# A change to a kernel

A Trainium2 kernel in raw Bass. Each change is traced through the code before it is run; then its result is given, and at the end why.

## The inputs

From the reference program:

~~~python
kernel_name = 'mk_gnn_preln_d2_gnn_r16_14cde9'
~~~

The reference program's inputs, by name, type and shape:

~~~text
x: float32 [3125, 256]
src: int32 [103125]
dst: int32 [103125]
edge_type_16: int32 [103125]
L0_gnn_W1: float32 [256, 256]
L0_gnn_b1: float32 [256]
L0_gnn_W2: float32 [256, 256]
L0_gnn_b2: float32 [256]
L0_gnn_W3: float32 [256, 256]
L0_gnn_b3: float32 [256]
L1_gnn_relvectors: float32 [16, 256]
L1_gnn_w_ih: float32 [768, 256]
L1_gnn_w_hh: float32 [768, 256]
L1_gnn_b_ih: float32 [768]
L1_gnn_b_hh: float32 [768]
~~~

## The kernel

This version passes the check below. Parts that the changes do not touch are left out, as marked.

~~~python
from contextlib import ExitStack
import concourse.bass as bass
from concourse import mybir
ALU = mybir.AluOpType
ACT = mybir.ActivationFunctionType
AX_X = mybir.AxisListType.X
F32, F16, I32 = mybir.dt.float32, mybir.dt.float16, mybir.dt.int32
RMAX = bass.bass_isa.ReduceOp.max
P = 128
EPS = 1e-5
BANK = 512
QUARTERS = 4
SUPER = QUARTERS * P
WINDOW = 20
SPAN = 7
BATCH = 2
PAIRS_KEPT = 3
REL_ROW = 64
PACK, PACK_BITS = 5, 6
STEP_LEAST, STEP_MOST = 2, 5
OFFSET_LOADS, LAST_WORDS_AT = (11, 18, 12), 4
RING = 4
REL_BANK, OUT_BANK = 4, 5
GROUP = 4
REL_STAGES = 4
EARLY = 21
SETTLE_FIRST, SETTLE_ODD, SETTLE_STEP = 11, 8, 17
OUT_SLOTS = 3
BEATS = 4
AGG_RING = 3
LOADS = 4
class Count:
    def __init__(self, sem, by=1):
        self.sem, self.by, self.n = sem, by, 0
    def up(self):
        self.n += self.by
        return self.sem, self.by
    @property
    def now(self):
        return self.sem, self.n
def program(nc, x, src, dst, rel, convs, relvec, w_ih_t, w_hh_t, b_ih, b_hh, x1_dram, table_dram, out):
    N, D = x.shape
    E = src.shape[0]
    R = relvec.shape[0]
    T = -(-N // P)
    TAIL = N - (T - 1) * P
    NS = -(-E // SUPER)
    Q = -(-NS // P)
    FULL = E // SUPER
    LEFT = E - FULL * SUPER
    KEYS = T * WINDOW
    OFFSETS = -(-NS // PACK)
    PAIRS = (NS + 1) // 2
    CW = (N + WINDOW) // 2 * 2
    HALVES = D // P
    G = 3 * D
    CHUNK = BANK
    NC = -(-N // CHUNK)
    IOTA = T * SPAN
    LAST_FULL = -(-LEFT // P)
# ... lines 61 to 63 left out
    SETTLES = EARLY + EARLY % 2
    SP, PE, DVE, ACTE, POOL = nc.sync, nc.tensor, nc.vector, nc.scalar, nc.gpsimd
    def rows(t):
        return P if t < T - 1 else TAIL
    with ExitStack() as ctx:
        def sb(name, shape, dt):
            return ctx.enter_context(nc.sbuf_tensor(name, shape, dt))
        def sem(name):
            return ctx.enter_context(nc.semaphore(name))
# ... lines 73 to 98 left out
        ps = ctx.enter_context(nc.psum_tensor("ps", [P, 8, BANK], F32))
        flat = count[:, :, :].rearrange("p t c -> p (t c)")
        at = [0]
        def early(n, dt=F32):
            words = flat[:, at[0]:at[0] + 2 * n]
            at[0] += 2 * n
            return words.bitcast(dt)
# ... lines 106 to 128 left out
        ASIDE = CW // 2 - CW // 2 % 2 - 68
        def aside(t, n, first=0):
            return count[:, t, ASIDE + first:ASIDE + first + n]
        ASIDES = 1 + 30 * (WINDOW - 1)
        EACH = QUARTERS * NS
# ... lines 134 to 147 left out
        COUNT_ROWS = 32 + WINDOW
# ... lines 149 to 155 left out
        def piece(of, n, dt=F16):
            size = n if dt == F16 else 2 * n
            words = of[:, at_piece[0]:at_piece[0] + size]
            at_piece[0] += size
            return words if dt == F16 else words.bitcast(dt)
# ... lines 161 to 168 left out
        carry_hot = [piece(flat_b, T * 2).rearrange("p (k i) -> p k i", i=2) for _ in range(PAIRS_KEPT)]
        rel_stage = [piece(flat_b, GROUP * WINDOW)[0:GROUP * WINDOW, :] for _ in range(REL_STAGES)]
        low_hot = [piece(flat_b, QUARTERS * P * 2).rearrange("p (j k i) -> p j k i", j=QUARTERS, i=2) for _ in range(PAIRS_KEPT)]
        assert at_piece[0] <= T * 2 * D
        GROUPS = -(-NS // GROUP)
        SQUARE = GROUP * WINDOW
        at_piece[0] = 0
        rel_rank_hot = [piece(params[:, :].bitcast(F16), 2 * QUARTERS * SQUARE).rearrange("p (n m k i) -> p n m k i", n=2 * QUARTERS, m=GROUP // 2, i=2)
                        for _ in range(2)]
        assert R <= WINDOW and SQUARE <= P
        def group_rows(g, n):
            return rel_rank_hot[g % 2][:, n, :, :, :]
        CHAPTER = 3
        CHAPTERS = -(-GROUPS // CHAPTER)
        rel_dram = x1_dram.rearrange("n d -> (n d)").bitcast(F16)[0:GROUPS * SQUARE * SQUARE].rearrange("(g r k) -> g r k", r=SQUARE, k=SQUARE)
        rel_rows = slice(REL_ROW, REL_ROW + R)
        chapter_counts = [node_a[rel_rows, T - 1, a, 0:CHAPTER * SQUARE].rearrange("p (g b k) -> p g b k", b=GROUP, k=WINDOW) for a in range(2)]
        at_piece[0] = 0
        w_ih_sb, w_hh_sb = (piece(flat_a, HALVES * G, F32).rearrange("p (f g) -> p f g", f=HALVES) for _ in range(2))
        bias_rz, bias_rz2 = piece(flat_a, 2 * D, F32), piece(flat_a, 2 * D, F32)
        bias_in, bias_hn = piece(flat_a, D, F32), piece(flat_a, D, F32)
        h_t = [piece(flat_a, HALVES * P, F32).rearrange("p (f n) -> p f n", f=HALVES) for _ in range(2)]
        gate_rz = [piece(flat_a, 2 * D, F32), bias_rz2]
        x1_tile = [xt[0][:, :], xt[1][:, :], piece(flat_a, D, F32)]
        h_tile = [scaled[0][:, :], scaled[1][:, :], piece(flat_a, D, F32)]
        AHEAD = len(x1_tile)
        H_BANK, RZ_BANK, N_BANK = 3, (4, 5), (6, 7)
        assert at_piece[0] <= T * 2 * D
        pads_set = sem("pads_set")
        starts_in, nexts_in, src_in, dst_in, types_in, asked_in = (
            sem(n) for n in ("starts_in", "nexts_in", "src_in", "dst_in", "types_in", "asked_in"))
        limits_set, firsts_negated, words_made, words_turned, offsets_made = (sem(n) for n in (
            "limits_set", "firsts_negated", "words_made", "words_turned", "offsets_made"))
        XG = (T - 1) // 6
        assert (T - 1) % 6 == 0
        x_in = [sem(f"x_in{g}") for g in range(XG + 1)]
        w_in = [sem(f"w{i}_in") for i in range(3)]
        biases_in = sem("biases_in")
        iotas_made, ident_zeroed, ident_made, ident16_made = (sem(n) for n in ("iotas_made", "ident_zeroed", "ident_made", "ident16_made"))
        low_split, rows_cast, keys_made = sem("low_split"), sem("rows_cast"), sem("keys_made")
        verdict_summed, rows_turned, keys_out, judged, verdict_in = (
            sem(n) for n in ("verdict_summed", "rows_turned", "keys_out", "judged", "verdict_in"))
        dve_seq, act_seq = Count(sem("dve_seq")), Count(sem("act_seq"))
        root_due, root_done = Count(sem("root_due")), Count(sem("root_done"))
        whole = (Q - 1) * P
        rest = FULL - whole
        PADS = 5 + QUARTERS
        def spread(v):
            return v.rearrange("(p d) -> p d", p=1).to_broadcast([P, v.shape[0]])
        def load_rows(engine, row, of, got):
            engine.dma_start(row[:, 0:Q - 1, :], of[0:whole * SUPER].rearrange("(q p e) -> p q e", p=P, e=SUPER)).then_inc(got, 16)
            engine.wait_ge(pads_set, PADS)
            for r0, r1 in ((0, rest // 16 * 16), (rest // 16 * 16, rest)):
                engine.dma_start(row[r0:r1, Q - 1, :], of[(whole + r0) * SUPER:(whole + r1) * SUPER].rearrange("(p e) -> p e", e=SUPER)).then_inc(got, 16)
            engine.dma_start(row[rest:rest + 1, Q - 1, 0:LEFT], of[FULL * SUPER:E].rearrange("(p e) -> p e", p=1)).then_inc(got, 16)
        def prepare_sp():
            load_rows(SP, src_row, src, src_in)
            load_rows(SP, dst_row, dst, dst_in)
            over = LAST_FULL * P - LEFT
            SP.dma_start(dst_row[rest:rest + 1, Q - 1, LEFT:LEFT + over], dst[E - over:E].rearrange("(p e) -> p e", p=1)).then_inc(dst_in, 16)
            SP.wait_ge(types_in, 64)
            for g in range(XG):
                SP.dma_start(h1[:, g * 6:g * 6 + 6, :],
                             x[g * 6 * P:(g * 6 + 6) * P, :].rearrange("(t p) d -> p t d", p=P)).then_inc(x_in[g], 16)
            SP.dma_start(h1[0:TAIL, T - 1, :], x[(T - 1) * P:N, :]).then_inc(x_in[XG], 16)
        def load_params_sp():
            for i in range(2):
                SP.dma_start(weight[i], convs[i][0].rearrange("(f p) d -> p f d", p=P)).then_inc(w_in[i], 16)
            for i in range(3):
                SP.dma_start(bias[i], spread(convs[i][1])).then_inc(biases_in, 16)
        def prepare_pool():
            POOL.wait_ge(ident_zeroed, 1)
            POOL.affine_select(out=ident[:, :], in_=ident[:, :], compare_op=ALU.not_equal, fill=1.0,
                               base=0, pattern=[[-1, P]], channel_multiplier=1).then_inc(ident_made, 1)
            POOL.iota(iota_i[:, :], pattern=[[1, IOTA], [0, 2]], base=0, channel_multiplier=0).then_inc(iotas_made, 1)
            POOL.iota(steps_w, pattern=[[0, Q], [1, WINDOW]], base=0, channel_multiplier=0).then_inc(iotas_made, 1)
        def prepare_act():
# ... lines 246 to 265 left out
            ACTE.activation(rel_r, rel_row, ACT.Copy).then_inc(rows_cast, 1)
            for bank, k in enumerate((rank_k, rel_k, key_k, carry_k)):
                turned_out(bank + 1, k)
        def turned_out(bank, k):
            ACTE.wait_ge(rows_turned, bank + 1)
            rows_of = ps[:, bank, :].bitcast(F16).rearrange("p (j s) -> p j s", j=QUARTERS)[:, :, 0:NS]
            ACTE.activation(k, rows_of[:, 0, :] if k is carry_k else rows_of, ACT.Copy).then_inc(keys_out, 1)
        def settled(u):
            return SETTLE_FIRST + SETTLE_STEP * (u // 2) + SETTLE_ODD * (u % 2)
        assert all(settled(u) * N > (u + 1) * P * FULL for u in range(SETTLES)) and settled(SETTLES - 1) < NS
        def prepare_dve():
# ... lines 277 to 280 left out
            DVE.memset(ident[:, :], 0.0).then_inc(ident_zeroed, 1)
            for r, limit in enumerate((SPAN - 1, 0, -1)):
                DVE.memset(limits[:, r, :], float(limit)).then_inc(limits_set, 1)
            DVE.wait_ge(limits_set, 3)
# ... lines 285 to 324 left out
            def most(j):
                DVE.wait_ge(*dve_seq.now)
                DVE.scalar_tensor_tensor(out=origin[:, :, j], in0=origin[:, :, j - 1], scalar=float(STEP_MOST),
                                         in1=dst_row[:, :, j * P] if j < QUARTERS - 1 else last_origin,
                                         op0=ALU.add, op1=ALU.min).then_inc(*dve_seq.up())
            def least(j):
                DVE.wait_ge(*dve_seq.now)
                DVE.scalar_tensor_tensor(out=origin[:, :, j], in0=origin[:, :, j - 1], scalar=float(STEP_LEAST), in1=origin[:, :, j],
                                         op0=ALU.add, op1=ALU.max).then_inc(*dve_seq.up())
            def key_and_node(q):
                DVE.scalar_tensor_tensor(out=key_f[:, q, :], in0=high_row[:, q, :], scalar=float(SPAN), in1=dst_row[:, q, :],
                                         op0=ALU.mult, op1=ALU.add).then_inc(*dve_seq.up())
# ... lines 337 to 396 left out
        def load_offsets(nth):
            first, n = sum(OFFSET_LOADS[:nth]), OFFSET_LOADS[nth]
            return nc.values_load_multi_w_load_instructions(
                offsets[:, first:first + n], engines=[mybir.EngineType.PE], min_val=0, max_val=(1 << PACK * PACK_BITS) - 1,
                skip_runtime_bounds_check_because="each step was cut to its two bits")[1]
        def span_of(s, j):
            if j == 0:
                return slice(0, SPAN)
            word, at_bit = offset_words[s // PACK], s % PACK * PACK_BITS
            steps = (word >> at_bit) & 3
            for before in range(1, j):
                steps = steps + ((word >> (at_bit + 2 * before)) & 3)
            return bass.ds(nc.s_assert_within(steps + STEP_LEAST * j, 0, WINDOW - SPAN,
                                              skip_runtime_bounds_check_because="origins are at most WINDOW - SPAN behind the first node"), SPAN)
        def prepare_pe():
            PE.wait_ge(ident16_made, 1)
            for bank, (row, ready, n) in enumerate(((low_r, rows_cast, 1), (rank_r, rows_cast, 1 + Q), (rel_r, rows_cast, 2 + Q),
                                                    (key_r, keys_made, 3), (carry_r, keys_made, 3))):
                PE.wait_ge(ready, n)
# ... lines 416 to 434 left out
        def inverse_root_act(src_ap, tmp):
            ACTE.wait_ge(root_due.sem, root_done.n + 1)
            ACTE.activation(tmp[0], src_ap, ACT.Sqrt).then_inc(*root_done.up())
        def inverse_root_dve(src_ap, dst_ap, tmp, nth):
            DVE.wait_ge(root_done.sem, nth)
            DVE.reciprocal(tmp[1], tmp[0]).then_inc(*dve_seq.up())
            DVE.wait_ge(*dve_seq.now)
            DVE.tensor_tensor(tmp[2], tmp[1], tmp[1], ALU.mult).then_inc(*dve_seq.up())
            DVE.wait_ge(*dve_seq.now)
            DVE.tensor_tensor(tmp[2], tmp[2], src_ap, ALU.mult).then_inc(*dve_seq.up())
            DVE.wait_ge(*dve_seq.now)
            DVE.tensor_scalar(tmp[2], tmp[2], -0.5, 1.5, ALU.mult, ALU.add).then_inc(*dve_seq.up())
            DVE.wait_ge(*dve_seq.now)
            DVE.tensor_tensor(dst_ap, tmp[1], tmp[2], ALU.mult).then_inc(*dve_seq.up())
            DVE.wait_ge(*dve_seq.now)
        x_stats, x_summed = sem("x_stats"), sem("x_summed")
        def x_stats_dve(t):
            m = rows(t)
            DVE.wait_ge(x_in[t // 6 if t < T - 1 else XG], 16)
            DVE.bn_stats(x_raw[0:m, t, :], h1[0:m, t, :]).then_inc(x_stats, 1)
        def x_sums_dve(first, end):
            DVE.wait_ge(x_stats, end)
            DVE.scalar_tensor_tensor(out=moments[:, first:end, 0], in0=x_raw[:, first:end, 1], scalar=-1.0, in1=x_raw[:, first:end, 4],
                                     op0=ALU.mult, op1=ALU.subtract).then_inc(x_summed, 1)
        def x_variance_dve():
            DVE.wait_ge(x_stats, T)
            half = D // 2
            DVE.tensor_tensor(newt[:, 0, :], x_raw[:, :, 1], x_raw[:, :, 4], ALU.subtract).then_inc(*dve_seq.up())
            DVE.tensor_tensor(newt[:, 1, :], x_raw[:, :, 2], x_raw[:, :, 5], ALU.add).then_inc(*dve_seq.up())
            DVE.wait_ge(*dve_seq.now)
            DVE.tensor_tensor(newt[:, 0, :], newt[:, 0, :], newt[:, 0, :], ALU.mult).then_inc(*dve_seq.up())
            DVE.wait_ge(*dve_seq.now)
            DVE.scalar_tensor_tensor(out=newt[:, 1, :], in0=newt[:, 0, :], scalar=half / 2.0, in1=newt[:, 1, :],
                                     op0=ALU.mult, op1=ALU.add).then_inc(*dve_seq.up())
            DVE.wait_ge(*dve_seq.now)
            DVE.tensor_scalar(newt[:, 3, :], newt[:, 1, :], 1.0 / D, EPS, ALU.mult, ALU.add).then_inc(*root_due.up())
        def x_root_act():
            inverse_root_act(newt[:, 3, :], [newt[:, i, :] for i in range(3)])
        def x_root_dve(nth):
            inverse_root_dve(newt[:, 3, :], rstd[:, :], [newt[:, i, :] for i in range(3)], nth)
        x1_in = [sem(f"x1_in{k}") for k in range(AHEAD)]
        out_done = [sem(f"out_done{k}") for k in range(AHEAD)]
        gru_w_in, gru_b_in = sem("gru_w_in"), sem("gru_b_in")
        h_made, h_turned, h_out, rz_done, n_done, biased, gates, n_sum, n_due, new_n, z_used, result = (sem(n) for n in (
            "h_made", "h_turned", "h_out", "rz_done", "n_done", "biased", "gates", "n_sum", "n_due", "new_n", "z_used", "result"))
        def gru_load_sp(order, i):
            t = order[i]
            SP.dma_start(x1_tile[i % AHEAD][0:rows(t), :], x1_dram[t * P:t * P + rows(t), :]).then_inc(x1_in[i % AHEAD], 16)
        def gru_begin_sp(order):
            for i in range(AHEAD):
                gru_load_sp(order, i)
            SP.dma_start(w_ih_sb, w_ih_t.rearrange("(f p) g -> p f g", p=P)).then_inc(gru_w_in, 16)
            SP.dma_start(w_hh_sb, w_hh_t.rearrange("(f p) g -> p f g", p=P)).then_inc(gru_w_in, 16)
            SP.dma_start(bias_rz, spread(b_ih[0:2 * D])).then_inc(gru_b_in, 16)
            SP.dma_start(bias_rz2, spread(b_hh[0:2 * D])).then_inc(gru_b_in, 16)
            SP.dma_start(bias_in, spread(b_ih[2 * D:G])).then_inc(gru_b_in, 16)
            SP.dma_start(bias_hn, spread(b_hh[2 * D:G])).then_inc(gru_b_in, 16)
        def gru_tile_sp(order, i):
            t, slot = order[i], i % AHEAD
            SP.wait_ge(result, i + 1)
            SP.dma_start(out[t * P:t * P + rows(t), :], h_tile[slot][0:rows(t), :]).then_inc(out_done[slot], 16)
            if i + AHEAD < T:
                gru_load_sp(order, i + AHEAD)
        def gru_end_sp():
            for k in range(AHEAD):
                SP.wait_ge(out_done[k], 16 * len(range(k, T, AHEAD)))
        def gru_h_act(order, i):
            t, slot = order[i], i % AHEAD
            m = rows(t)
            ACTE.wait_ge(x1_in[slot], 16 * (i // AHEAD + 1))
            if i >= AHEAD:
                ACTE.wait_ge(out_done[slot], 16 * (i // AHEAD))
            ACTE.activation(h_tile[slot][0:m, :], x1_tile[slot][0:m, :], ACT.Relu, bias=negmr[0:m, t:t + 1],
                            scale=rstd[0:m, t:t + 1]).then_inc(h_made, 1)
        def gru_turn_act(order, i):
            m = rows(order[i])
            ACTE.wait_ge(h_turned, i + 1)
            if i >= 2:
                ACTE.wait_ge(n_done, i - 1)
            ACTE.activation(h_t[i % 2][:, :, 0:m],
                            ps[:, H_BANK, 0:HALVES * P].rearrange("p (f n) -> p f n", f=HALVES)[:, :, 0:m],
                            ACT.Copy).then_inc(h_out, 1)
        def gru_tile_act(order, i):
            m, k = rows(order[i]), i % 2
            if i == 0:
                gru_h_act(order, 0)
                gru_turn_act(order, 0)
            if i + 1 < T:
                gru_h_act(order, i + 1)
                gru_turn_act(order, i + 1)
            ACTE.wait_ge(biased, i + 1)
            ACTE.activation(gate_rz[k][0:m, :], gate_rz[k][0:m, :], ACT.Sigmoid).then_inc(gates, 1)
            ACTE.wait_ge(n_due, i + 1)
            ACTE.activation(work[k][0:m, :], work[k][0:m, :], ACT.Tanh).then_inc(new_n, 1)
        def gru_turn_pe(order, i):
            m = rows(order[i])
            PE.wait_ge(h_made, i + 1)
            if i:
                PE.wait_ge(h_out, i)
            for f in range(HALVES):
                turned = PE.transpose(ps[:, H_BANK, f * P:f * P + m], h_tile[i % AHEAD][0:m, f * P:(f + 1) * P], ident[0:m, 0:m])
            turned.then_inc(h_turned, 1)
        def gru_tile_pe(order, i, sums):
            m, k = rows(order[i]), i % 2
            if i == 0:
                gru_turn_pe(order, 0)
                PE.wait_ge(gru_w_in, 32)
            PE.wait_ge(h_out, i + 1)
            if i >= 2:
                PE.wait_ge(n_sum, i - 1)
            rz, nn = RZ_BANK[k], N_BANK[k]
            hs = [h_t[k][:, f, 0:m] for f in range(HALVES)]
            for n, (l, w, f) in enumerate([(sums[f], w_ih_sb, f) for f in range(HALVES)] +
                                          [(hs[f], w_hh_sb, f) for f in range(HALVES)]):
                done = PE.matmul(ps[0:m, rz, 0:2 * D], l, w[:, f, 0:2 * D], start=(n == 0), stop=(n == 2 * HALVES - 1))
            done.then_inc(rz_done, 1)
            for col, ls, w in ((0, sums, w_ih_sb), (D, hs, w_hh_sb)):
                for f in range(HALVES):
                    done = PE.matmul(ps[0:m, nn, col:col + D], ls[f], w[:, f, 2 * D:G], start=(f == 0), stop=(f == HALVES - 1))
            done.then_inc(n_done, 1)
            if i + 1 < T:
                gru_turn_pe(order, i + 1)
        def gru_tile_dve(order, i):
            m, k, slot = rows(order[i]), i % 2, i % AHEAD
            rz, nn = RZ_BANK[k], N_BANK[k]
            rz_gate, v, h = gate_rz[k], work[k][0:m, :], h_tile[slot][0:m, :]
            if i == 0:
                DVE.wait_ge(gru_b_in, 64)
                DVE.tensor_tensor(bias_rz, bias_rz, bias_rz2, ALU.add).then_inc(*dve_seq.up())
                DVE.wait_ge(*dve_seq.now)
            DVE.wait_ge(rz_done, i + 1)
            if i >= 2:
                DVE.wait_ge(result, i - 1)
            DVE.tensor_tensor(rz_gate[0:m, :], ps[0:m, rz, :], bias_rz[0:m, :], ALU.add).then_inc(biased, 1)
            DVE.wait_ge(n_done, i + 1)
            DVE.tensor_tensor(v, ps[0:m, nn, D:2 * D], bias_hn[0:m, :], ALU.add).then_inc(*dve_seq.up())
            DVE.wait_ge(*dve_seq.now)
            DVE.wait_ge(gates, i + 1)
            DVE.tensor_tensor(v, v, rz_gate[0:m, 0:D], ALU.mult).then_inc(*dve_seq.up())
            DVE.wait_ge(*dve_seq.now)
            DVE.tensor_tensor(v, ps[0:m, nn, 0:D], v, ALU.add).then_inc(n_sum, 1)
            DVE.wait_ge(n_sum, i + 1)
            DVE.tensor_tensor(v, v, bias_in[0:m, :], ALU.add).then_inc(n_due, 1)
            DVE.wait_ge(new_n, i + 1)
            DVE.tensor_tensor(h, h, v, ALU.subtract).then_inc(*dve_seq.up())
            DVE.wait_ge(*dve_seq.now)
            DVE.tensor_tensor(h, h, rz_gate[0:m, D:2 * D], ALU.mult).then_inc(z_used, 1)
            DVE.tensor_tensor(v, v, x1_tile[slot][0:m, :], ALU.add).then_inc(*dve_seq.up())
            DVE.wait_ge(z_used, i + 1)
            DVE.wait_ge(*dve_seq.now)
            DVE.tensor_tensor(h, h, v, ALU.add).then_inc(result, 1)
        for engine in (SP, PE, DVE, ACTE, POOL):
            engine.wait_ge(verdict_in, 1)
        verdict_reg = nc.values_load(verdict_i[0:1, 0:1], min_val=0, max_val=(3 * Q * QUARTERS + Q) * P + 3 + SETTLES)
        (hot_made, win_done, win_written, ranks_ready, counts_done, hist_due, degrees_done, factors_ready,
         table_high, table_ready, tile_looped, chunk_looped) = (sem(n) for n in (
             "hot_made", "win_done", "win_written", "ranks_ready", "counts_done", "hist_due", "degrees_done",
             "factors_ready", "table_high", "table_ready", "tile_looped", "chunk_looped"))
        w_early_in, bias1_in, small_in = [sem(f"w_early_in{i}") for i in range(2)], sem("bias1_in"), sem("small_in")
        rel_counted, rel_out, rel_placed = (sem(n) for n in ("rel_counted", "rel_out", "rel_placed"))
        rel_stored = [sem(f"rel_stored{k}") for k in range(REL_STAGES)]
        chapter_in = [sem(f"chapter_in{k}") for k in range(2)]
        x_turned, x_turned_out, x_weighted, tail_cleared = (sem(n) for n in ("x_turned", "x_turned_out", "x_weighted", "tail_cleared"))
        x_centred = [sem(f"x_centred{i}") for i in range(2)]
        ranks_counted, counts_out, columns_read = sem("ranks_counted"), sem("counts_out"), sem("columns_read")
        early_stored = [sem(f"early_stored{k}") for k in range(2)]
        RELOADS = [(first, min(first + 6, EARLY)) for first in range(0, EARLY, 6)]
        early_in = [sem(f"early_in{g}") for g in range(len(RELOADS))]
        abs_made, abs_summed, small_maxed, small_reduced, scales_ready = (sem(n) for n in (
# ... lines 604 to 609 left out
        XS = len(x_tile)
# ... lines 611 to 614 left out
        order = [t for c in chunks for t in tiles_of[c]]
        place = {t: i for i, t in enumerate(order)}
        done_before = [sum(len(tiles_of[c]) for c in chunks[:i]) for i in range(NC + 1)]
        SCALE_STEPS = 6
        SUMS_AT = 6
        CENTRE_AT = 6
        TURN_AT = 8
        COUNTS_AT = 24
        COLUMNS_AT = 7
        COLUMNS_OUT_AT = 16
        LATER_TURNS = 8
        VARIANCE_AT = T + 1
        NODES_AT = WINDOW
        LOW_AT = NODES_AT + 1
        HIGH_AT = LOW_AT + 2 * Q
        WEIGHT_AT = 28
        SCALE_AT = 33
        DEGREE_AT = 36
        WEIGH_AT = 40
        FACTORS_AT = 42
        AHEAD_ACT = 2
        LOW_PART_AT = WEIGH_AT + 8
        OUT_AT, OUT_LOW_AT = 5, 9
        assert HIGH_AT < WEIGHT_AT and WEIGHT_AT // BEATS * BEATS + BEATS <= DEGREE_AT - BEATS and TURN_AT + T <= WEIGH_AT
        assert SCALE_AT + SCALE_STEPS <= FACTORS_AT < BEATS * ASIDES // (WINDOW - 1)
        PRODUCTS_FROM = (WEIGH_AT + T) // BEATS + 2
        early_products = [(u, t, part) for u in range(EARLY) for t in range(T) for part in range(2)]
        LAST_PRODUCTS = 24
        products_after = [-(-max(s + 1 - PRODUCTS_FROM, 0) * (len(early_products) - LAST_PRODUCTS) // (NS - PRODUCTS_FROM)) for s in range(NS)]
        products_after[-1] = len(early_products)
        assert all(settled(u) < s for s, n in enumerate(products_after) for u, _, _ in early_products[:n])
        summed_at = [next(s for s in range(NS) if products_after[s] >= (u + 1) * 2 * T) for u in range(EARLY)]
        def out_slot(u):
            return ps[:, OUT_BANK + u % OUT_SLOTS, 0:D]
        def turned_x(t):
            return h1[:, t, :].rearrange("p (f n) -> p f n", f=HALVES)
        RANKS = ps[0:COUNT_ROWS, 5, 0:EACH // 2].rearrange("p (j s) -> p j s", j=2)
        CNT, HIST = ps[:, 5, 0:WINDOW * Q], ps[:, 5, WINDOW * Q:WINDOW * Q + T]
        def turned(t):
            bank = 6 if t <= LATER_TURNS else 6 + t % 2
            return ps[:, bank, 0:D].rearrange("p (f n) -> p f n", f=HALVES)
        COLUMNS = ps[:, 7, :].rearrange("p (i d) -> p i d", i=2)
        def weighed(t):
            return ps[:, 5 + t % 3, 0:D]
# ... lines 659 to 661 left out
        def early_dram(first, end):
            size = P * 2 * D
            return flat_dram[first * size:end * size].rearrange("(t p d) -> p t d", p=P, d=2 * D)
        def window(s):
            return ps[:, s % RING, 0:KEYS].rearrange("p (t w) -> p t w", w=WINDOW)
        def load_starts(engine_type, s):
            n = min(LOADS, NS - s)
            return nc.values_load_multi_w_load_instructions(
                starts[:, s:s + n], engines=[engine_type], min_val=0, max_val=N - 1,
                skip_runtime_bounds_check_because="the verdict above: every start is a destination, 0 to N - 1")[1]
        def lanes(q):
            return min(P, NS - q * P)
        def build_pe():
            PE.wait_ge(keys_out, 5)
            offset_words.extend(load_offsets(1))
            for s in range(NS):
# ... lines 678 to 686 left out
                for j in range(QUARTERS):
                    low = low_hot[k][:, j, :, i]
                    keys = next_keys
                    def sources():
                        return PE.matmul(window(s)[:, :, keys], low, key_hot[k][:, j, :, i].rearrange("p (t w) -> p t w", w=SPAN),
                                         start=(s == 0 and j == 0), stop=(j == QUARTERS - 1), skip_group_check=True)
# ... lines 693 to 697 left out
                    else:
                        if s + 1 < NS:
                            PE.matmul(window(s + 1)[:, :, 0], low, carry_hot[k][:, :, i], start=True, stop=False, skip_group_check=True)
                        if s % GROUP == GROUP - 1 or s + 1 == NS:
                            relations_pe(s // GROUP)
# ... lines 703 to 717 left out
        def relations_pe(g):
            if g:
                PE.wait_ge(rel_out, g)
            for j in range(QUARTERS):
                last = PE.matmul(ps[0:SQUARE, REL_BANK, 0:SQUARE], group_rows(g, j).rearrange("p m k i -> p (m k i)"),
                                 group_rows(g, QUARTERS + j).rearrange("p m k i -> p m i k"),
                                 start=(j == 0), stop=(j == QUARTERS - 1))
            last.then_inc(rel_counted, 1)
# ... lines 726 to 785 left out
        def one_hot(to, keys, first, width):
            n = keys.shape[1]
            iota = iota2[:, 2 * first:2 * (first + width)].rearrange("p (k j) -> p k j", j=2).unsqueeze(1).to_broadcast([P, n, width, 2])
            return DVE.tensor_tensor(to, iota, keys.unsqueeze(2).to_broadcast([P, n, width, 2]), ALU.is_equal)
        def loops(op, first=0, end=T, engine=DVE):
            step = CW + P
            full = min(end, T - 1)
            diagonal = flat[:, first * step:first * step + (full - first) * step].rearrange("p (t c) -> p t c", c=step)[:, :, 0:P]
            done = engine.tensor_tensor(diagonal, diagonal, ident16[:, :].unsqueeze(1).to_broadcast([P, full - first, P]), op)
            if end == T:
                done.then_inc(*dve_seq.up())
                tail = count[0:TAIL, T - 1, (T - 1) * P:N]
                done = DVE.tensor_tensor(tail, tail, ident16[0:TAIL, 0:TAIL], op)
            return done
        def build_dve():
            DVE.wait_ge(keys_out, 5)
# ... lines 802 to 895 left out
        def small_max_dve():
            DVE.wait_ge(abs_made, 3)
            DVE.tensor_reduce(bounds[:, 4:6], small_abs[:, 0:2 * HALVES].rearrange("p (i f) -> p i f", i=2), AX_X, ALU.max).then_inc(small_maxed, 1)
            DVE.tensor_reduce(bounds[:, 6:7], small_abs[:, 2 * HALVES:], AX_X, ALU.max).then_inc(small_maxed, 1)
        def columns_max_dve():
            DVE.wait_ge(abs_summed, 1)
            DVE.tensor_reduce(fours[:, 0:2], COLUMNS, AX_X, ALU.max).then_inc(columns_read, 1)
        def scale_dve(step):
            TOP = 16.0
# ... lines 905 to 930 left out
        def out_table(u):
            return staged[u % 2] if u < EARLY else node_b[:, u, :, :]
        def out_bias_dve(u):
            m, k = rows(u), u % 2
            DVE.wait_ge(conv_done, u + 1)
            DVE.wait_ge(bias1_in, 16)
            if u >= 2:
                DVE.wait_ge(node_scaled, u - 1)
            DVE.scalar_tensor_tensor(out=work[k][0:m, :], in0=out_slot(u)[0:m, :], scalar=newt[0:m, 1, u:u + 1], in1=xt[1][0:m, :],
                                     op0=ALU.mult, op1=ALU.add).then_inc(conv_read, 1)
        def out_shape_act(u):
            m, k = rows(u), u % 2
            ACTE.wait_ge(conv_read, u + 1)
            if u >= 2:
                ACTE.wait_ge(node_ready, u - 1)
            ACTE.activation(shaped[k][0:m, :], work[k][0:m, :], ACT.Relu, scale=dscale[0:m, u:u + 1]).then_inc(node_scaled, 1)
            ACTE.wait_ge(node_scaled, u + 1)
            if 2 <= u < EARLY:
                ACTE.wait_ge(early_stored[k], 16 * (u // 2))
            ACTE.activation(out_table(u)[0:m, 0, :], shaped[k][0:m, :], ACT.Copy).then_inc(node_high, 1)
        def out_low_dve(u):
            m, k = rows(u), u % 2
            DVE.wait_ge(node_high, u + 1)
            DVE.tensor_tensor(out_table(u)[0:m, 1, :], shaped[k][0:m, :], out_table(u)[0:m, 0, :], ALU.subtract).then_inc(node_ready, 1)
# ... lines 955 to 1014 left out
        def build_sp():
# ... lines 1016 to 1021 left out
            def store(u):
                SP.wait_ge(node_ready, u + 1)
                SP.dma_start(early_dram(u, u + 1)[:, 0, :], staged[u % 2].rearrange("p a d -> p (a d)")).then_inc(early_stored[u % 2], 16)
# ... lines 1025 to 1035 left out
            for k in range(REL_STAGES):
                SP.wait_ge(rel_stored[k], 16 * len(range(k, GROUPS, REL_STAGES)))
            for g, (first, end) in enumerate(RELOADS):
                for u in range(stored, end):
                    store(u)
# ... lines 1041 to 1049 left out
            def rel_rows_of(b, g0, g1):
                first = b // 2 * 2 * WINDOW + b % 2
                return rel_dram[g0:g1, first:first + 2 * R - 1:2, b * WINDOW:(b + 1) * WINDOW].rearrange("g r k -> r g k")
# ... lines 1053 to 1066 left out
        H_LAYER = HALVES * NC
        def sums_pe(h, nodes, c, f, tail_rows, ready_at, between):
            cols = min(CHUNK, N - c * CHUNK)
            b = h % AGG_RING
            if h >= AGG_RING:
                PE.wait_ge(sums_out, h - AGG_RING + 1)
            first = ready_at is not None
            sources = [t for t in order if t != T - 1] if first else range(T - 1)
            for n, t in enumerate([T - 1, *sources] if h % 2 and tail_rows == TAIL else [*sources, T - 1]):
                k = P if t < T - 1 else tail_rows
                if first:
# ... lines 1078 to 1084 left out
                between(n)
        def conv_pe(j, i, t, at_col, sums):
            m, b = rows(t), 4 + j % 4
            PE.wait_ge(conv_read, j - 3)
            for f in range(HALVES):
                done = PE.matmul(ps[0:m, b, 0:D], sums[:, f, at_col:at_col + m], weight[i % 2][:, f, :], start=(f == 0),
                                 stop=(f == HALVES - 1))
            done.then_inc(conv_done, 1)
        def first_ready(t):
            return (early_in[t // 6], 16) if t < EARLY else (node_ready, t + 1)
        def nothing(n):
            pass
        def layers_pe():
# ... lines 1098 to 1107 left out
            for layer, nodes in ((1, node_b), (2, node_a)):
                h0 = (layer - 1) * H_LAYER
                for i, c in enumerate(chunks):
                    for f in range(HALVES):
                        ready_at = None if i or f else first_ready if layer == 1 else (lambda t: (node_ready, T + place[t] + 1))
# ... lines 1113 to 1119 left out
            due = []
            for i, c in enumerate(chunks):
                for f in range(HALVES):
                    def between(n):
                        if n == T // 2 and due:
                            gru_pe(h0, due.pop(0))
# ... lines 1126 to 1132 left out
        def convs_pe(layer, h0, i):
            c = chunks[i]
            PE.wait_ge(sums_out, h0 + HALVES * (i + 1))
            PE.wait_ge(w_in[layer], 16)
            for t in tiles_of[c]:
                conv_pe(layer * T + place[t], layer, t, t * P - c * CHUNK, agg)
        gru_sums = [[agg[:, f, :] for f in range(HALVES)], [weight[f].rearrange("p f d -> p (f d)") for f in range(HALVES)]]
        def gru_pe(h0, n):
            t = order[n]
            i = chunks.index(t * P // CHUNK)
            at_col = t * P - chunks[i] * CHUNK
            PE.wait_ge(sums_out, h0 + HALVES * (i + 1))
            gru_tile_pe(order, n, [gru_sums[i % 2][f][:, at_col:at_col + rows(t)] for f in range(HALVES)])
        def node_factor_dve(i):
            DVE.tensor_scalar(dscale[:, :], dinv[:, :], scales[:, i:i + 1], None, ALU.mult).then_inc(*dve_seq.up())
            DVE.wait_ge(*dve_seq.now)
        def relu_tiles_dve(layer, tiles, first, nodes_next):
            for n, t in enumerate([*tiles, None]):
                if n:
                    before, j = tiles[n - 1], first + n - 1
# ... lines 1153 to 1170 left out
        def layers_dve():
# ... lines 1172 to 1178 left out
            DVE.wait_ge(biases_in, 32)
            for i, c in enumerate(chunks):
                relu_tiles_dve(1, tiles_of[c], T + done_before[i], node_a)
            relation = slice(REL_ROW, REL_ROW + R)
# ... lines 1183 to 1185 left out
            DVE.scalar_tensor_tensor(out=node_b[relation, T - 1, 1, :], in0=xt[0][relation, :], scalar=scales[relation, 2:3],
                                     in1=node_b[relation, T - 1, 0, :], op0=ALU.mult, op1=ALU.subtract).then_inc(rel_table, 1)
            for i, c in enumerate(chunks):
                if i == NC - 1:
                    DVE.wait_ge(sums_done, 2 * H_LAYER)
# ... lines 1191 to 1226 left out
        def node_high_act(j, t, nodes_next):
            m, k = rows(t), t % 2
            ACTE.wait_ge(node_scaled, j + 1)
            ACTE.activation(nodes_next[0:m, t, 0, :], scaled[k][0:m, :], ACT.Copy).then_inc(node_high, 1)
        def sums_act(h, to, cols, inverse_scale):
            ACTE.wait_ge(sums_done, h + 1)
            ACTE.activation(to[:, 0:cols], ps[:, h % AGG_RING, 0:cols], ACT.Copy, scale=inverse_scale).then_inc(sums_out, 1)
        def layers_act():
            for u in range(EARLY, T):
                out_shape_act(u)
            for i, c in enumerate(chunks):
                if i:
                    for t in tiles_of[chunks[i - 1]]:
# ... lines 1240 to 1249 left out
            h0 = H_LAYER
            for i, c in enumerate(chunks):
                if i:
                    norm_act(chunks[i - 1])
# ... lines 1254 to 1263 left out
            due = []
            for i, c in enumerate(chunks):
                for f in range(HALVES):
                    if due:
                        gru_tile_act(order, due.pop(0))
                    if i >= 2:
                        ACTE.wait_ge(n_done, done_before[i - 1])
                    sums_act(h0 + HALVES * i + f, gru_sums[i % 2][f], min(CHUNK, N - c * CHUNK), scales[:, 5:6])
                    if due:
# ... lines 1273 to 1293 left out
            def load_x(n):
                t, slot = order[n], n % XS
                if n >= XS:
                    SP.wait_ge(x1_shaped, n - XS + 1)
                    SP.wait_ge(x1_out[slot], 16 * (n // XS))
                SP.dma_start(x_tile[slot][0:rows(t), :], x[t * P:t * P + rows(t), :]).then_inc(x_again[slot], 16)
# ... lines 1300 to 1361 left out
        hot = early(N)
        sums = early(HALVES * N).rearrange("p (f n) -> p f n", f=HALVES)
        message, relation_row = early(D), early(D)
        source_id, target_id, relation_id = (early(1, I32) for _ in range(3))
# ... lines 1366 to 1376 left out
        EDGE_BLOCKS, EDGES_LEFT = E // P, E % P
        banks = [(c, c * BANK, min(BANK, N - c * BANK)) for c in range(-(-N // BANK))]
        def settle(engine):
            engine.wait_ge(*pe_seq.now)
            engine.wait_ge(*dve_seq.now)
            engine.wait_ge(*act_seq.now)
        def block_sp(k, ids, table, relations):
            SP.dma_start(target_id[0:k, :], ids(dst)).then_inc(target_here, 16)
            if table is not None:
                SP.dma_start(source_id[0:k, :], ids(src)).then_inc(source_here, 16)
            if relations:
                SP.dma_start(relation_id[0:k, :], ids(rel)).then_inc(relation_here, 16)
            SP.wait_ge(block_done, 1)
            SP.sem_inc(block_done, -1)
        def block_dve(k):
            DVE.wait_ge(target_here, 16)
            DVE.sem_inc(target_here, -16)
            DVE.tensor_scalar(hot[0:k, :], node_iota[0:k, :], target_id[0:k, :], None, ALU.is_equal).then_inc(hot_here, 1)
        def block_pool(k, layer, table, relations):
            if table is not None:
                POOL.wait_ge(source_here, 16)
                POOL.sem_inc(source_here, -16)
                POOL.indirect_dma_start(out=message[0:k, :], out_offset=None, in_=table,
                                        in_offset=bass.IndirectOffsetOnAxis(ap=source_id[0:k, 0:1], axis=0)).then_inc(message_here[layer].sem, 16)
            if relations:
                POOL.wait_ge(relation_here, 16)
                POOL.sem_inc(relation_here, -16)
                POOL.indirect_dma_start(out=relation_row[0:k, :], out_offset=None, in_=relvec,
                                        in_offset=bass.IndirectOffsetOnAxis(ap=relation_id[0:k, 0:1], axis=0)).then_inc(row_here.sem, 16)
        def block_pe(k, nth, f, layer, table, relations):
            PE.wait_ge(hot_here, 1)
            PE.sem_inc(hot_here, -1)
            if table is None:
                for t in range(T):
                    m = rows(t)
                    last = PE.matmul(ps[0:m, 0, t:t + 1], hot[0:k, t * P:t * P + m], ones_g[0:k, 0:1], start=False,
                                     stop=False, skip_group_check=True)
            else:
                PE.wait_ge(message_here[layer].sem, nth * 16 + (message_here[layer].n + 16))
                for c, start, cols in banks:
                    last = PE.matmul(ps[:, c, 0:cols], message[0:k, f * P:(f + 1) * P], hot[0:k, start:start + cols],
                                     start=False, stop=False, skip_group_check=True)
            if relations:
                PE.wait_ge(row_here.sem, nth * 16 + (row_here.n + 16))
                for c, start, cols in banks:
                    last = PE.matmul(ps[:, c, 0:cols], relation_row[0:k, f * P:(f + 1) * P], hot[0:k, start:start + cols],
                                     start=False, stop=False, skip_group_check=True)
            last.then_inc(block_done, 1)
        def each_edge_block(f, layer=None, table=None, relations=False):
            def block(k, nth, ids):
                block_sp(k, ids, table, relations)
                block_dve(k)
                block_pool(k, layer, table, relations)
                block_pe(k, nth, f, layer, table, relations)
            with nc.Fori(0, EDGE_BLOCKS) as i:
                block(P, i, lambda v: v[0:EDGE_BLOCKS * P].rearrange("(b p) -> b p", p=P)[bass.ds(i, 1), :].rearrange("b p -> p b"))
            if EDGES_LEFT:
                block(EDGES_LEFT, EDGE_BLOCKS, lambda v: v[EDGE_BLOCKS * P:E].rearrange("(p b) -> p b", b=1))
            for gathered, used in ((message_here[layer or 0], table is not None), (row_here, relations)):
                gathered.n += 16 * (EDGE_BLOCKS + (EDGES_LEFT > 0)) * used
        def clear_pe(bank, cols, start):
            PE.matmul(ps[:, bank, 0:cols], zeros_g[:, 0:P], zeros_g[:, 0:cols], start=start, stop=not start,
                      skip_group_check=True).then_inc(*pe_seq.up())
        def sum_all(layer, nodes, with_loops, relations):
# ... lines 1441 to 1445 left out
            for f in range(HALVES):
# ... lines 1447 to 1452 left out
                if with_loops:
                    for t in range(T):
                        m, c = rows(t), t * P // BANK
                        PE.matmul(ps[:, c, t * P - c * BANK:t * P - c * BANK + m], nodes[0:m, t, f * P:(f + 1) * P],
                                  ident[0:m, 0:m], start=False, stop=False, skip_group_check=True).then_inc(*pe_seq.up())
                for c, _, cols in banks:
                    clear_pe(c, cols, False)
                settle(DVE)
                for c, start, cols in banks:
                    DVE.tensor_copy(sums[:, f, start:start + cols], ps[:, c, 0:cols]).then_inc(*dve_seq.up())
        def product_pe(t, w):
            settle(PE)
            for f in range(HALVES):
                last = PE.matmul(ps[0:rows(t), 7, 0:D], sums[:, f, t * P:t * P + rows(t)], w[:, f, :], start=(f == 0),
                                 stop=(f == HALVES - 1))
            last.then_inc(*pe_seq.up())
        def relu_dve(t, i, following):
            m, k = rows(t), t % 2
            settle(DVE)
            DVE.scalar_tensor_tensor(out=work[k][0:m, :], in0=ps[0:m, 7, 0:D], scalar=dinv[0:m, t:t + 1], in1=bias[i][0:m, :],
                                     op0=ALU.mult, op1=ALU.add).then_inc(*dve_seq.up())
            DVE.wait_ge(*dve_seq.now)
            DVE.tensor_scalar(following[0:m, t, :], work[k][0:m, :], 0.0, dinv[0:m, t:t + 1], ALU.max, ALU.mult).then_inc(*dve_seq.up())
        def load_x_sp(t):
            m, k = rows(t), t % 2
            settle(SP)
            SP.wait_ge(*x1_stored[k].now)
            SP.dma_start(xt[k][0:m, :], x[t * P:t * P + m, :]).then_inc(*x_again_in[k].up())
        def residual_dve(t):
            m, k = rows(t), t % 2
            settle(DVE)
            DVE.scalar_tensor_tensor(out=work[k][0:m, :], in0=ps[0:m, 7, 0:D], scalar=dinv[0:m, t:t + 1], in1=bias[2][0:m, :],
                                     op0=ALU.mult, op1=ALU.add).then_inc(*dve_seq.up())
            DVE.wait_ge(*dve_seq.now)
            DVE.wait_ge(*x_again_in[k].now)
            DVE.tensor_tensor(xt[k][0:m, :], xt[k][0:m, :], work[k][0:m, :], ALU.add).then_inc(*dve_seq.up())
            DVE.wait_ge(*dve_seq.now)
        def store_x1_sp(t):
            m, k = rows(t), t % 2
            SP.wait_ge(*dve_seq.now)
            SP.dma_start(x1_dram[t * P:t * P + m, :], xt[k][0:m, :]).then_inc(*x1_stored[k].up())
        def moments_dve(t):
            m, k = rows(t), t % 2
            DVE.bn_stats(stats[0:m, k, :], xt[k][0:m, :]).then_inc(*dve_seq.up())
            DVE.wait_ge(*dve_seq.now)
            DVE.bn_aggr(moments[0:m, t, :], stats[0:m, k, :]).then_inc(*dve_seq.up())
            DVE.wait_ge(*dve_seq.now)
            DVE.tensor_scalar(newt[0:m, 3, t:t + 1], moments[0:m, t, 1:2], EPS, None, ALU.add).then_inc(*root_due.up())
        def deviation_dve(t):
            m = rows(t)
            inverse_root_dve(newt[0:m, 3, t:t + 1], rstd[0:m, t:t + 1], [newt[0:m, i, t:t + 1] for i in range(3)], root_due.n)
            DVE.scalar_tensor_tensor(out=negmr[0:m, t:t + 1], in0=moments[0:m, t, 0:1], scalar=-1.0,
                                     in1=rstd[0:m, t:t + 1], op0=ALU.mult, op1=ALU.mult).then_inc(*dve_seq.up())
        def norm_relu_act(t, to, of):
            m = rows(t)
            settle(ACTE)
            ACTE.activation(to[0:m, t, :], of, ACT.Relu, bias=negmr[0:m, t:t + 1], scale=rstd[0:m, t:t + 1]).then_inc(*act_seq.up())
        with nc.Else():
# ... lines 1511 to 1536 left out
            each_edge_block(0)
            clear_pe(0, T, False)
            settle(DVE)
            DVE.tensor_scalar(newt[:, 3, :], ps[:, 0, 0:T], 1.0, None, ALU.add).then_inc(*root_due.up())
# ... lines 1541 to 1543 left out
            for t in range(T):
                DVE.tensor_scalar(a32[0:rows(t), t, :], a32[0:rows(t), t, :], dinv[0:rows(t), t:t + 1], None,
                                  ALU.mult).then_inc(*dve_seq.up())
            for i, (nodes, following) in enumerate(((a32, b32), (b32, a32))):
                sum_all(i, nodes, True, False)
                for t in range(T):
                    product_pe(t, weight[i])
                    relu_dve(t, i, following)
            sum_all(2, a32, True, False)
            settle(SP)
            SP.dma_start(weight[0], convs[2][0].rearrange("(f p) d -> p f d", p=P)).then_inc(w_again_in, 16)
            PE.wait_ge(w_again_in, 16)
            for t in range(T):
# ... lines 1557 to 1563 left out
                norm_relu_act(t, b32, xt[t % 2][0:rows(t), :])
            sum_all(3, b32, False, True)
            settle(SP)
            SP.wait_ge(*x1_stored[0].now)
# ... lines 1568 to 1571 left out
            for n in range(T):
                gru_tile_pe(range(T), n, [sums[:, f, n * P:n * P + rows(n)] for f in range(HALVES)])
                gru_tile_dve(range(T), n)
                gru_tile_act(range(T), n)
                gru_tile_sp(range(T), n)
            gru_end_sp()
_INPUTS = ("x", "src", "dst", "edge_type_16", "L0_gnn_W1", "L0_gnn_b1", "L0_gnn_W2", "L0_gnn_b2", "L0_gnn_W3",
           "L0_gnn_b3", "L1_gnn_relvectors", "L1_gnn_w_ih", "L1_gnn_w_hh", "L1_gnn_b_ih", "L1_gnn_b_hh")
def kernel(**inputs):
# ... lines 1581 to 1583 left out
    from concourse.bass_utils import run_bass_kernel_spmd
    nc = bacc.Bacc("TRN2", target_bir_lowering=False, num_devices=1, dynamic_dma_scratch_size=1024)
    arrays, ap = {}, {}
    for name in _INPUTS:
# ... lines 1588 to 1592 left out
        ap[name] = nc.dram_tensor(f"in_{name}", a.shape, mb.dt.from_np(a.dtype), kind="ExternalInput").ap()
    shape = tuple(arrays["in_x"].shape)
    out = nc.dram_tensor("out_0", shape, mb.dt.float32, kind="ExternalOutput").ap()
    x1 = nc.dram_tensor("x1_scratch", shape, mb.dt.float32, kind="Internal").ap()
    table = nc.dram_tensor("table_scratch", shape, mb.dt.float32, kind="Internal").ap()
    convs = [(ap[f"L0_gnn_W{i}"], ap[f"L0_gnn_b{i}"]) for i in (1, 2, 3)]
    program(nc, ap["x"], ap["src"], ap["dst"], ap["edge_type_16"], convs, ap["L1_gnn_relvectors"], ap["L1_gnn_w_ih"],
            ap["L1_gnn_w_hh"], ap["L1_gnn_b_ih"], ap["L1_gnn_b_hh"], x1, table, out)
    result = run_bass_kernel_spmd(nc, [arrays], core_ids=[0])
    return result.results[0]["out_0"]
~~~

## The check

Each version is built for the chip and then run in the instruction-level simulator with its race detector on. The run must end, and the outputs must be finite and agree with the reference within bounds. A version can fail by a data race, a semaphore race, a deadlock, NaN or inf, wrong values, a read of memory that it has not written, or a refusal by the build. The simulator fills memory that was never written with NaN and refuses most reads of bytes that still belong to an earlier tile.

## Change 1, to the kernel above

~~~diff
--- before.py
+++ after.py
@@ -27,7 +27,7 @@
 SETTLE_FIRST, SETTLE_ODD, SETTLE_STEP = 11, 8, 17
 OUT_SLOTS = 3
 BEATS = 4
-AGG_RING = 3
+AGG_RING = 2
 LOADS = 4
 class Count:
     def __init__(self, sem, by=1):
@@ -192,7 +192,7 @@
         x1_tile = [xt[0][:, :], xt[1][:, :], piece(flat_a, D, F32)]
         h_tile = [scaled[0][:, :], scaled[1][:, :], piece(flat_a, D, F32)]
         AHEAD = len(x1_tile)
-        H_BANK, RZ_BANK, N_BANK = 3, (4, 5), (6, 7)
+        NH_BANK, H_BANK, RZ_BANK, NI_BANK = 2, 3, (4, 5), (6, 7)
         assert at_piece[0] <= T * 2 * D
         pads_set = sem("pads_set")
         starts_in, nexts_in, src_in, dst_in, types_in, asked_in = (
@@ -475,8 +475,8 @@
         x1_in = [sem(f"x1_in{k}") for k in range(AHEAD)]
         out_done = [sem(f"out_done{k}") for k in range(AHEAD)]
         gru_w_in, gru_b_in = sem("gru_w_in"), sem("gru_b_in")
-        h_made, h_turned, h_out, rz_done, n_done, biased, gates, n_sum, n_due, new_n, z_used, result = (sem(n) for n in (
-            "h_made", "h_turned", "h_out", "rz_done", "n_done", "biased", "gates", "n_sum", "n_due", "new_n", "z_used", "result"))
+        h_made, h_turned, h_out, rz_done, nh_done, nh_read, n_done, biased, gates, n_sum, new_n, z_used, result = (sem(n) for n in (
+            "h_made", "h_turned", "h_out", "rz_done", "nh_done", "nh_read", "n_done", "biased", "gates", "n_sum", "new_n", "z_used", "result"))
         def gru_load_sp(order, i):
             t = order[i]
             SP.dma_start(x1_tile[i % AHEAD][0:rows(t), :], x1_dram[t * P:t * P + rows(t), :]).then_inc(x1_in[i % AHEAD], 16)
@@ -524,7 +524,7 @@
                 gru_turn_act(order, i + 1)
             ACTE.wait_ge(biased, i + 1)
             ACTE.activation(gate_rz[k][0:m, :], gate_rz[k][0:m, :], ACT.Sigmoid).then_inc(gates, 1)
-            ACTE.wait_ge(n_due, i + 1)
+            ACTE.wait_ge(n_sum, i + 1)
             ACTE.activation(work[k][0:m, :], work[k][0:m, :], ACT.Tanh).then_inc(new_n, 1)
         def gru_turn_pe(order, i):
             m = rows(order[i])
@@ -539,24 +539,29 @@
             if i == 0:
                 gru_turn_pe(order, 0)
                 PE.wait_ge(gru_w_in, 32)
-            PE.wait_ge(h_out, i + 1)
             if i >= 2:
                 PE.wait_ge(n_sum, i - 1)
-            rz, nn = RZ_BANK[k], N_BANK[k]
+            rz, ni = RZ_BANK[k], NI_BANK[k]
             hs = [h_t[k][:, f, 0:m] for f in range(HALVES)]
-            for n, (l, w, f) in enumerate([(sums[f], w_ih_sb, f) for f in range(HALVES)] +
-                                          [(hs[f], w_hh_sb, f) for f in range(HALVES)]):
-                done = PE.matmul(ps[0:m, rz, 0:2 * D], l, w[:, f, 0:2 * D], start=(n == 0), stop=(n == 2 * HALVES - 1))
+            for f in range(HALVES):
+                PE.matmul(ps[0:m, rz, 0:2 * D], sums[f], w_ih_sb[:, f, 0:2 * D], start=(f == 0), stop=False)
+            PE.wait_ge(h_out, i + 1)
+            for f in range(HALVES):
+                done = PE.matmul(ps[0:m, rz, 0:2 * D], hs[f], w_hh_sb[:, f, 0:2 * D], start=False, stop=(f == HALVES - 1))
             done.then_inc(rz_done, 1)
-            for col, ls, w in ((0, sums, w_ih_sb), (D, hs, w_hh_sb)):
-                for f in range(HALVES):
-                    done = PE.matmul(ps[0:m, nn, col:col + D], ls[f], w[:, f, 2 * D:G], start=(f == 0), stop=(f == HALVES - 1))
+            if i:
+                PE.wait_ge(nh_read, i)
+            for f in range(HALVES):
+                done = PE.matmul(ps[0:m, NH_BANK, 0:D], hs[f], w_hh_sb[:, f, 2 * D:G], start=(f == 0), stop=(f == HALVES - 1))
+            done.then_inc(nh_done, 1)
+            for f in range(HALVES):
+                done = PE.matmul(ps[0:m, ni, 0:D], sums[f], w_ih_sb[:, f, 2 * D:G], start=(f == 0), stop=(f == HALVES - 1))
             done.then_inc(n_done, 1)
             if i + 1 < T:
                 gru_turn_pe(order, i + 1)
         def gru_tile_dve(order, i):
             m, k, slot = rows(order[i]), i % 2, i % AHEAD
-            rz, nn = RZ_BANK[k], N_BANK[k]
+            rz, ni = RZ_BANK[k], NI_BANK[k]
             rz_gate, v, h = gate_rz[k], work[k][0:m, :], h_tile[slot][0:m, :]
             if i == 0:
                 DVE.wait_ge(gru_b_in, 64)
@@ -566,15 +571,16 @@
             if i >= 2:
                 DVE.wait_ge(result, i - 1)
             DVE.tensor_tensor(rz_gate[0:m, :], ps[0:m, rz, :], bias_rz[0:m, :], ALU.add).then_inc(biased, 1)
-            DVE.wait_ge(n_done, i + 1)
-            DVE.tensor_tensor(v, ps[0:m, nn, D:2 * D], bias_hn[0:m, :], ALU.add).then_inc(*dve_seq.up())
-            DVE.wait_ge(*dve_seq.now)
+            DVE.wait_ge(nh_done, i + 1)
+            DVE.tensor_tensor(v, ps[0:m, NH_BANK, 0:D], bias_hn[0:m, :], ALU.add).then_inc(nh_read, 1)
+            DVE.wait_ge(nh_read, i + 1)
             DVE.wait_ge(gates, i + 1)
             DVE.tensor_tensor(v, v, rz_gate[0:m, 0:D], ALU.mult).then_inc(*dve_seq.up())
             DVE.wait_ge(*dve_seq.now)
-            DVE.tensor_tensor(v, ps[0:m, nn, 0:D], v, ALU.add).then_inc(n_sum, 1)
-            DVE.wait_ge(n_sum, i + 1)
-            DVE.tensor_tensor(v, v, bias_in[0:m, :], ALU.add).then_inc(n_due, 1)
+            DVE.tensor_tensor(v, v, bias_in[0:m, :], ALU.add).then_inc(*dve_seq.up())
+            DVE.wait_ge(*dve_seq.now)
+            DVE.wait_ge(n_done, i + 1)
+            DVE.tensor_tensor(v, ps[0:m, ni, 0:D], v, ALU.add).then_inc(n_sum, 1)
             DVE.wait_ge(new_n, i + 1)
             DVE.tensor_tensor(h, h, v, ALU.subtract).then_inc(*dve_seq.up())
             DVE.wait_ge(*dve_seq.now)
~~~

### Trace

1. The hunks, in order.
- `AGG_RING` goes from 3 to 2. It sets the PSUM bank in `sums_pe` and `sums_act` (`h % AGG_RING`) and the threshold on `sums_out`.
- The bank names become `NH_BANK` 2, `H_BANK` 3, `RZ_BANK` 4/5, `NI_BANK` 6/7.
- The semaphores lose `n_due` and gain `nh_done` and `nh_read`.
- ACT's tanh waits on `n_sum` instead of `n_due`.
- In `gru_tile_pe` the `h_out` wait moves behind the two input products of rz. The hidden n product goes to bank 2 with its own semaphores. The input n product stays in bank 6/7.
- `gru_tile_dve` reads bank 2, multiplies by r, adds `bias_in`, and last adds bank 6/7.

2. Sizes. `KEYS = T * WINDOW` must fit a 512-word bank, `(T - 1) % 6 == 0`, and `EARLY` 21 is below T, so T = 25. `rz_gate` holds 2·D while bank rz is read whole with 512 columns, so D = 256 and `HALVES` = 2. NC is 7, and `H_LAYER` is 14. A product of 512 fp32 columns fills exactly one bank, and the n products take 256.

3. Ring of two: does any `h` overwrite a bank still being read? h = 0 uses bank 0, h = 1 bank 1. h = 2 uses bank 0 after `PE.wait_ge(sums_out, h - AGG_RING + 1)`, that is 1, which is the completion of the ACT copy for h = 0. h = 15 uses bank 1 after 14 copies (h = 0 to 13), the last of them from bank 1. h = 41 waits for 40, covering h = 39 in bank 1. ACT reads `ps[:, h % AGG_RING, ...]` with the same constant. The bank guard is exact at every trip.

4. The start of the layers: banks 0 to 3 were windows of the build. The first sums used banks 0, 1, 2 and now use 0 and 1, then 0 again under its wait. Part of the guard between the last windows and the sums is in left-out lines of `layers_pe` and `sums_pe`, but the set of banks entered without a ring wait only shrinks.

5. Can the tighter ring close a cycle? For chunk i in layers 1 and 2, PE at h = 2i wants 2i-1 copies and at h = 2i+1 wants 2i copies, all of chunk i-1. The printed ACT loop handles chunk i-1's tiles only under `if i:`, in the pass of chunk i. Copies 2i-2 and 2i-1 thus precede that tile work. A cycle needs the products of chunk i-1 to be issued only after the sums of chunk i+1 have begun. The placement of `convs_pe` is left out, so that is a small remaining doubt, not a finding.

6. The same for the GRU phase. ACT waits `n_done, done_before[i - 1]` before the copies of chunk i, that is for the tiles of chunks 0 to i-2. PE pops one tile from `due` at `n == T // 2` of each sum, and further pops are left out. PE at the first sum of chunk i waits only for the first copy of chunk i-1, whose `n_done` wait asks for tiles of chunks up to i-3; that copy also stands behind `gru_tile_act` of the first tile of chunk i-2, which PE issues at `n == T // 2` of the first sum of chunk i-1. No printed wait points forward.

7. Bank 2 as `NH_BANK`: who else touches it? With the ring at two, the sums of this phase stay in 0 and 1, `conv_pe` uses `4 + j % 4`, and the transposes use 3. In the fallback, `sum_all` used bank 2 for columns 1024 to 1535 and DVE copied it out. SP's `settle(SP)` after `sum_all(3, ...)` waits for `dve_seq`. Are the x1 loads behind it? The call itself is in left-out lines, but `gru_tile_pe` at i = 0 still begins with `gru_turn_pe`, whose `h_made` wait comes from ACT after `x1_in`. The first bank 2 write also follows `h_out`, as the bank 6 write once did. The first matmul has `start=(f == 0)`, which clears the stale bits of that bank.

8. Bank 2, trip by trip. Tile 0: no wait, matmuls, `nh_done` = 1; DVE waits 1, reads, `nh_read` = 1. Tile 1: PE waits `nh_read` 1 before writing. Tile 12: waits 12, the read of tile 11. Tile 24: waits 24. One buffer, strictly alternated, so no DVE read meets a PE write in bank 2.

9. Does that alternation deadlock? At tile i, PE needs DVE's read for tile i-1, which follows `rz_done` i and `nh_done` i (already issued by PE) and DVE's end of tile i-2. That end needs `new_n` i-1 from ACT. PE already needs `h_out` i+1, and that copy stands in ACT's `gru_tile_act(i-1)`, behind the tanh of tile i-2. The transpose it needs was issued by PE at the end of tile i-1. So no new dependency on ACT appears.

10. The early rz products: what did the moved `h_out` wait protect? They read `sums` and `w_ih_sb` only. At tile 0 `gru_w_in` 32 is waited first, and `gru_pe` waits `sums_out`. In the fallback the `sums` are ordered by the `h_made` chain of step 7. Bank rz at tile 0 is likewise behind `h_made`, whose x1 data exists only once the last convolutions were read. At tile i ≥ 2, `PE.wait_ge(n_sum, i - 1)` covers tile i-2. Its `n_sum` operation stands behind `gates`, and the sigmoid behind `biased`, so the read of rz is complete. The hidden half has `start=False` in the same bank with the same rows and nothing clears that bank between: a correct accumulation.

11. Bank 6/7: the last read at tile i-2 is the operation that raises `n_sum` itself, and PE has waited for i-1. Tile 2 waits 1, tile 24 waits 23. Bank 6 is free then.

12. SBUF reuse. `h_t[i % 2]` is rewritten by ACT after `n_done, i - 1`. The input n product is now the last group and raises `n_done`. The hidden products stand ahead of it, and the Trainium skill's TensorE page says that matmuls complete in program order, so `h_t` has been read. The sums buffers are read last by exactly the `n_done` matmul.

13. DVE arithmetic on `v = work[k]`. Is the first write safe? At i ≥ 2 it follows `result, i - 1`, whose operation is the last reader of the same `work[k]`. Then `nh_read`, `dve_seq`, `dve_seq`, `n_done` stand between each in-place pair. The skill's VectorE page warns that its drain does not protect a same-engine read-after-write; each pair here has a completion wait. The value is r·(hn + b_hn) + b_in + in, the same formula in another order of rounding.

14. Tanh: ACT waits `n_sum` i+1, raised by the last addition, so `v` is final; DVE waits `new_n` before touching it. A later DVE write to `work[k]` is two tiles away. Each addition has at most one PSUM input, and all outputs are fp32 SBUF, which is legal.

15. Counts and names. `n_due` and `N_BANK` have no remaining printed reader. `dve_seq` gains four per tile before and after (the bias_hn step left it, the bias_in step entered). One semaphore more is taken; the full total cannot be formed.

16. Weighing. No fault follows from the printed lines. The riskiest new access is the hidden product into bank 2, closed by `PE.wait_ge(nh_read, i)` and by the ring kept to banks 0 and 1. The next is the early rz product, closed by `n_sum` and by the `h_made` wait at tile 0. The remaining doubt lies in the unseen placement of convolutions against the shorter ring. The forecast is a pass.

Verdict before the run: it passes the check (chance of passing: 88 in 100).

### Result

The version passed the check. It also gave the right result on a Trainium2 chip.

## Why change 1 passed

A near version failed with a data race:

~~~text
PsumBankConflict: PSUM bank conflict (core 0): DVE READ(ps) and the earlier PE WRITE(ps) both use PSUM bank 6, partitions 0-31, and nothing orders them: the earlier instruction is PE instruction #4324 and engine DVE is only synchronized with PE instructions through #4322.
Prior Instruction I-12252 :  PE Matmult out=[dt.float32@ps_set+3072:[[4096, 128], [1, 256]]] in=[dt.float32@node_a_set+1280:[[6400, 128], [1, 256]], dt.float32@agg_set+512:[[1024, 128], [1, 128]]] start_tensor_calc=False stop_tensor_calc=True tile_size=(128, 128) tile_position=(0, 0)  update:S[n_done]++1
[cut]
~~~

From that version to this one (the hunks that bear on the fault; 2 others are left out):

~~~diff
--- before.py
+++ after.py
@@ -28,5 +28,5 @@
 OUT_SLOTS = 3
 BEATS = 4
-AGG_RING = 3
+AGG_RING = 2
 LOADS = 4
 class Count:
@@ -193,5 +193,5 @@
         h_tile = [scaled[0][:, :], scaled[1][:, :], piece(flat_a, D, F32)]
         AHEAD = len(x1_tile)
-        H_BANK, RZ_BANK, N_BANK = 3, (4, 5), (6, 7)
+        NH_BANK, H_BANK, RZ_BANK, NI_BANK = 2, 3, (4, 5), (6, 7)
         assert at_piece[0] <= T * 2 * D
         pads_set = sem("pads_set")
@@ -476,6 +476,6 @@
         out_done = [sem(f"out_done{k}") for k in range(AHEAD)]
         gru_w_in, gru_b_in = sem("gru_w_in"), sem("gru_b_in")
-        h_made, h_turned, h_out, rz_done, nh_done, n_done, biased, gates, n_sum, new_n, z_used, result = (sem(n) for n in (
-            "h_made", "h_turned", "h_out", "rz_done", "nh_done", "n_done", "biased", "gates", "n_sum", "new_n", "z_used", "result"))
+        h_made, h_turned, h_out, rz_done, nh_done, nh_read, n_done, biased, gates, n_sum, new_n, z_used, result = (sem(n) for n in (
+            "h_made", "h_turned", "h_out", "rz_done", "nh_done", "nh_read", "n_done", "biased", "gates", "n_sum", "new_n", "z_used", "result"))
         def gru_load_sp(order, i):
             t = order[i]
@@ -550,13 +550,17 @@
                 done = PE.matmul(ps[0:m, rz, 0:2 * D], hs[f], w_hh_sb[:, f, 0:2 * D], start=False, stop=(f == HALVES - 1))
             done.then_inc(rz_done, 1)
-            for col, ls, w, ended in ((D, hs, w_hh_sb, nh_done), (0, sums, w_ih_sb, n_done)):
-                for f in range(HALVES):
-                    done = PE.matmul(ps[0:m, nn, col:col + D], ls[f], w[:, f, 2 * D:G], start=(f == 0), stop=(f == HALVES - 1))
-                done.then_inc(ended, 1)
+            if i:
+                PE.wait_ge(nh_read, i)
+            for f in range(HALVES):
+                done = PE.matmul(ps[0:m, NH_BANK, 0:D], hs[f], w_hh_sb[:, f, 2 * D:G], start=(f == 0), stop=(f == HALVES - 1))
+            done.then_inc(nh_done, 1)
+            for f in range(HALVES):
+                done = PE.matmul(ps[0:m, ni, 0:D], sums[f], w_ih_sb[:, f, 2 * D:G], start=(f == 0), stop=(f == HALVES - 1))
+            done.then_inc(n_done, 1)
             if i + 1 < T:
                 gru_turn_pe(order, i + 1)
         def gru_tile_dve(order, i):
             m, k, slot = rows(order[i]), i % 2, i % AHEAD
-            rz, nn = RZ_BANK[k], N_BANK[k]
+            rz, ni = RZ_BANK[k], NI_BANK[k]
             rz_gate, v, h = gate_rz[k], work[k][0:m, :], h_tile[slot][0:m, :]
             if i == 0:
@@ -569,6 +573,6 @@
             DVE.tensor_tensor(rz_gate[0:m, :], ps[0:m, rz, :], bias_rz[0:m, :], ALU.add).then_inc(biased, 1)
             DVE.wait_ge(nh_done, i + 1)
-            DVE.tensor_tensor(v, ps[0:m, nn, D:2 * D], bias_hn[0:m, :], ALU.add).then_inc(*dve_seq.up())
-            DVE.wait_ge(*dve_seq.now)
+            DVE.tensor_tensor(v, ps[0:m, NH_BANK, 0:D], bias_hn[0:m, :], ALU.add).then_inc(nh_read, 1)
+            DVE.wait_ge(nh_read, i + 1)
             DVE.wait_ge(gates, i + 1)
             DVE.tensor_tensor(v, v, rz_gate[0:m, 0:D], ALU.mult).then_inc(*dve_seq.up())
~~~

The early read of the hidden n product was the likeliest place for a break. DVE now starts on it at `nh_done`, while PE goes straight on to the input n product.

The near version put both products in one bank, `ps[0:m, nn, col:col + D]`, and DVE read columns `D:2 * D` after `nh_done` alone. The message names a PE write at `ps_set+3072`, bank 6, columns 0 to 255, with `update:S[n_done]++1`. That is #4324, the end of the input product. DVE was synchronized only through #4322, likely the `nh_done` matmul. The DVE read is likely the `bias_hn` addition, since the message prints only `READ(ps)`. Disjoint columns do not help: the Trainium skill's PSUM page guards by bank and quadrant, which the message applies.

Here the hidden product goes to `NH_BANK` 2 and the input product to bank 6 or 7. Bank 2 is free because `AGG_RING = 2` keeps the sums in banks 0 and 1. Its single buffer is kept by `PE.wait_ge(nh_read, i)`. In the kernel before the change, `DVE.wait_ge(n_done, i + 1)` stood before both reads.

The trace in hindsight. The forecast was right. Steps 7 and 8 decided it: bank 2 has no other user in this phase, and `nh_read` alternates its writes and reads. Step 11 covers the input product's bank. The trace does not state outright that the early read is safe because the next product lies in another bank, but its bank lists contain that fact.

Step 14 is false in "A later DVE write to `work[k]` is two tiles away": `DVE.tensor_tensor(v, v, x1_tile[slot][0:m, :], ALU.add)` writes it in the same tile, after `new_n`. The conclusion stands.

Steps 4, 5 and 6 rested partly on left-out lines. The pass settles the doubt over the shorter ring for the path that ran; the printed result does not say whether the fallback ran.

To carry over. When a semaphore is split so that a reader may start on one PSUM product while PE computes the next, check that the two products lie in different banks or at least different quadrants, not merely different columns, and that a wait guards the reuse of the new bank.
